# A change to a kernel

A Trainium2 kernel in raw Bass. Each change is traced through the code before it is run; then its result is given, and at the end why.

## The inputs

From the reference program:

~~~python
kernel_name = 'mk_macaron_d1_jaxref_r8_261d13'
~~~

The reference program's inputs, by name, type and shape:

~~~text
L0_attn_resid: float32 [4, 1024, 128]
L0_attn_W_Q: float32 [128, 16, 64]
L0_attn_W_K: float32 [128, 16, 64]
L0_attn_W_V: float32 [128, 16, 64]
L0_attn_W_out: float32 [64, 16, 128]
L0_attn_b_out: float32 [128]
L0_ffn_wqkv: float32 [2, 128, 1536]
L0_ffn_q_scale: float32 [2, 64]
L0_ffn_k_scale: float32 [2, 64]
L0_ffn_wo: float32 [2, 512, 128]
L0_ffn_ln_g: float32 [2, 128]
L0_ffn_ln_b: float32 [2, 128]
L0_ffn_w1: float32 [2, 128, 682]
L0_ffn_b1: float32 [2, 682]
L0_ffn_w2: float32 [2, 341, 128]
L0_ffn_b2: float32 [2, 128]
~~~

## The kernel

This version passes the check below. Parts that the changes do not touch are left out, as marked.

~~~python
from contextlib import ExitStack
import concourse.bass as bass
from concourse import mybir
F32 = mybir.dt.float32
BF16 = mybir.dt.bfloat16
F32R = mybir.dt.float32r
ACT = mybir.ActivationFunctionType
ALU = mybir.AluOpType
AX = mybir.AxisListType
P = 128
BANK = 512
GROUP = BANK // P
# ... lines 13 to 15 left out
def build_program(nc, x_in, wq_t, wk_t, wv, w_out, b_out, wqkv, qk_scale, wo, ln_g, ln_b,
                  w1, b1, w2, b2, rot_cos, rot_sin, local_mask, not_first, causal_mask, identity,
                  out):
    B, TOKENS, DIM = x_in.shape
    T = TOKENS // P
    DEPTH, _, INNER3 = wqkv.shape
    INNER = INNER3 // 3
    DH = qk_scale.shape[3]
    HEADS = INNER // DH
    PAIRS = HEADS // 2
    HID = w2.shape[1]
    HC = (HID + P - 1) // P
    HROWS = [min(P, HID - P * j) for j in range(HC)]
    NT = DEPTH * T
    W = P // 2
    AH = wq_t.shape[1]
    ADH = wq_t.shape[0]
    APAIRS = AH // 2
    CAUSAL_SCALE = float(ADH) ** -0.5
    assert DIM == P and DH == W and ADH == W and B * P == BANK and INNER == BANK
    with ExitStack() as ctx:
        def sb(name, shape, dt=F32, at=ctx):
            return at.enter_context(nc.sbuf_tensor(name, shape, dt))
# ... lines 39 to 41 left out
        ident = sb("ident", [P, P])
# ... lines 43 to 75 left out
        xn = sb("xn", [P, T, P])
        local = ExitStack()
        y = sb("y", [P, B, NT, P], at=local)
        h_hi = sb("h_hi", [P, 2, B, P + 4], F32R, at=local)
# ... lines 80 to 87 left out
        v_cur = sb("v_cur", [P, B, INNER], at=local)
# ... lines 89 to 104 left out
        xn_parts = sb("xn_parts", [P, 2, T * P], F32R, at=causal)
        m_sb = sb("m_sb", [P, 2, APAIRS, 2, P], F32R, at=causal)
        wv_hi = sb("wv_hi", [P, AH * ADH], F32R, at=causal)
        wv_lo = sb("wv_lo", [P, AH * ADH], F32R, at=causal)
        wout_sb = sb("wout_sb", [P, APAIRS, P], at=causal)
        ca_p = sb("ca_p", [P, 2, 2, T * P], at=causal)
# ... lines 111 to 125 left out
        ps_v = bank("ps_v")
        ps_t = bank("ps_t")
        ps_s = bank("ps_s", 2)
        ps_w = bank("ps_w")
# ... lines 130 to 137 left out
        names = """
            ln_stats ln_aggr ln_veps ln_rstd ln_out
            wqkv_hi wqkv_ready w1_hi w1_ready b1_folded b1_ready
            zeroed row_zeroed turned_in h_hi h_ready
            qk_made squared rot_cos rot_sin rotated summed clamped powered scaled
            q_turned k_turned q_ready k_ready s_made max_ready exp_done inverted
            p_lo_turned p_hi_turned pt_lo pt_hi v_made v_ready z_made z_normed z_turned z_ready
            o_made y1_ready
# ... lines 146 to 152 stand in the diff
        v_own = [sem(f"v_own{b}") for b in range(B)]
        v_prev = [sem(f"v_prev{b}") for b in range(B)]
        def wait(eng, s, n):
            if not isinstance(n, int) or n > 0:
                eng.wait_ge(s, n)
# ... lines 158 to 161 left out
        NU = NT * B
# ... lines 163 to 171 left out
        def unit(v):
            return 0 <= v < NU
        def tile(m):
            return 0 <= m < NT
        def pe_stack(pe, p):
            U, N = NU * p, NT * p
            def turn_in(i):
                if i < T:
                    pe.wait_ge(S["ln_out"], T * p + i + 1)
                else:
                    pe.wait_ge(S["y2_done"], N + i - T + 1)
                for b in range(B):
                    mm = pe.transpose(ps_w[:, P * b:P * b + P], y[:, b, i, :], ident[:])
                mm.then_inc(S["turned_in"], 1)
            def fold_bias():
                pe.wait_ge(const_loaded, CONSTS)
                for lay in range(DEPTH):
                    for c_ in range(2):
                        for j in range(HC):
                            at = (2 * lay + c_) * HC + j
                            cols = slice(HID * c_ + P * j, HID * c_ + P * j + HROWS[j])
                            mm = pe.matmul(ps_t[0:HROWS[j], at:at + 1], raw_w1(lay)[:, cols],
                                           b_col[:, lay:lay + 1], start=True, stop=True)
                mm.then_inc(S["b1_folded"], 1)
            for s in range(-1, SLOTS):
                i, k = divmod(s, B)
                lay = min(i, NT - 1) // T
                def project(dst, c_, b):
                    cols = slice(INNER * c_, INNER * c_ + INNER)
                    for n, (part_h, part_w) in enumerate(PARTS):
                        mm = pe.matmul(dst, (h_hi, h_lo)[part_h][:, i % 2, b, 0:P],
                                       (wqkv_hi, wqkv_lo)[part_w][:, lay, cols],
                                       start=(n == 0), stop=(n == len(PARTS) - 1))
                    return mm
# ... lines 206 to 216 left out
                def project_v():
                    wait(pe, S["v_ready"], U + s)
                    project(ps_v[:, :], 2, k).then_inc(S["v_made"], 1)
# ... lines 220 to 239 left out
                def project_out(v):
                    pe.wait_ge(S["z_ready"], U + v + 1)
                    for j in range(PAIRS):
                        mm = pe.matmul(ps_z[:, 0:P], z_t[:, j, :], wo_sb[:, v // B // T, j, :],
                                       start=(j == 0), stop=(j == PAIRS - 1))
                    mm.then_inc(S["o_made"], 1)
# ... lines 246 to 278 left out
                def values(v):
                    m, b = v // B, v % B
                    wait(pe, S["y1_ready"], U + v)
                    pe.wait_ge(S["v_ready"], U + v + 1)
                    pe.wait_ge(v_own[b], 16 * (N + m + 1))
                    wait(pe, v_prev[b], 16 * ((NT - 1) * p + m))
                    pe.wait_ge(S["pt_lo"], U + v + 1)
                    pe.wait_ge(S["pt_hi"], U + v + 1)
                    for h in range(HEADS):
                        for w in range(2):
                            mm = pe.matmul(ps_z[W * w:W * w + W, DH * h:DH * h + DH],
                                           probs_t[:, slot(h), W * w:W * w + W],
                                           (v_mix, v_cur)[w][:, b, DH * h:DH * h + DH],
                                           start=True, stop=True, skip_group_check=True)
                    mm.then_inc(S["z_made"], 1)
# ... lines 294 to 311 left out
                def widen(m, j):
# ... lines 313 to 323 left out
                    for c_, dst in enumerate(wide_banks(j)):
                        cols = slice(HID * c_ + P * j, HID * c_ + P * j + HROWS[j])
                        for n, (part_h, part_w) in enumerate(PARTS):
                            mm = pe.matmul(dst[0:HROWS[j], :], (w1_hi, w1_lo)[part_w][:, m // T, cols],
# ... lines 328 to 377 left out
        def wide_banks(j):
            return ((ps_qk[:, 0:BANK], ps_qk[:, BANK:2 * BANK]), (ps_t, ps_w),
                    (ps_s[:, 0:BANK], ps_s[:, BANK:2 * BANK]))[j]
        def act_stack(act, p):
            U, N = NU * p, NT * p
            sc = nc.scalar
            def place_tile(i):
# ... lines 385 to 391 stand in the diff
                        e = sc.copy(part[W:P, par, :, 0], part[W:P, 1 - par, :, P])
                    else:
                        e = sc.activation(part[W:P, par, :, 0], src[W:P, :, 0], ACT.Copy, scale=0.0)
                e.then_inc(S["h_hi"], 1)
            def split_rest():
                act.wait_ge(const_loaded, CONSTS)
                for lay in range(1, DEPTH):
                    for c_ in range(3):
                        cols = slice(INNER * c_, INNER * c_ + INNER)
# ... lines 401 to 405 left out
            for s in range(-1, SLOTS):
                i, k = divmod(s, B)
                def square():
                    act.wait_ge(S["qk_made"], U + s + 1)
                    wait(act, S["summed"], U + s)
                    sc.activation(sq[:, :, :, :], ps_qk[:, :], ACT.Square).then_inc(S["squared"], 1)
# ... lines 412 to 417 left out
                def p_out(v):
                    act.wait_ge(S["p_lo_turned"], U + v + 1)
                    sc.copy(probs_t[:, 0:GROUP, :], ps_t[:, :]).then_inc(S["pt_lo"], 1)
                    act.wait_ge(S["p_hi_turned"], U + v + 1)
                    sc.copy(probs_t[:, GROUP:HEADS, :], ps_w[:, :]).then_inc(S["pt_hi"], 1)
                def exponentials(v, half):
                    if half == 0:
                        act.wait_ge(S["max_ready"], U + v + 1)
                        wait(act, S["inverted"], U + v - 1)
                    for h in range(GROUP * half, GROUP * half + GROUP):
                        e = sc.activation(probs[:, h, :], ps_s[:, P * h:P * h + P], ACT.Exp,
# ... lines 429 to 440 stand in the diff
                def gelu(m, j):
                    act.wait_ge(S["gv_made"], HC * (N + m) + j + 1)
                    if j == 0:
                        wait(act, S["w2_made"], N + m)
                    sc.activation(u_t[0:HROWS[j], j, :], wide_banks(j)[1][0:HROWS[j], :], ACT.Gelu,
                                  bias=b1_col[0:HROWS[j], m // T, 1, j:j + 1]).then_inc(S["gelu_done"], 1)
                def z_out(v):
                    act.wait_ge(S["z_turned"], U + v + 1)
                    sc.copy(z_t[:, :, :], ps_z[:, :].rearrange("p (j t) -> p j t", j=PAIRS))\
                      .then_inc(S["z_ready"], 1)
                def heads_out():
                    act.wait_ge(S["m_made"], AH - 3)
                    for g, done in enumerate(("m_hi", "m_hi", "ca_pt_act", "ca_exp")):
                        src = (ps_qk, ps_s)[g // 2][:, BANK * (g % 2):BANK * (g % 2) + BANK]
                        sc.copy(m_sb[:, g // 2, GROUP * (g % 2):GROUP * (g % 2) + GROUP, 0, :],
                                src.rearrange("p (h k) -> p h k", h=GROUP)).then_inc(S[done], 1)
# ... lines 457 to 466 stand in the diff
                    exponentials(s - 2, 0)
                if k == 1 and tile(i - 2):
                    hidden_out(i - 2)
                if k == 2 and tile(i + 1):
# ... lines 471 to 478 stand in the diff
                if wide:
                    sc.activation(warm[:, 0:1], eps_t[:, 0:1], ACT.Gelu)
                    gelu(i - 2, 0)
                    gelu(i - 2, 1)
                if unit(s - 3):
                    z_out(s - 3)
                if wide:
                    gelu(i - 2, 2)
                    sc.activation(warm[:, 1:2], eps_t[:, 0:1], ACT.Exp)
                if p == 0 and s == NU + 4:
                    heads_out()
# ... lines 490 to 497 stand in the diff
            v.tensor_copy(ident_bf[:, :], ident[:, :])
            v.tensor_copy(cmask[:, :, :], probs[:, 3:5, :])
            v.tensor_copy(half_ident[:, :, :], probs[:, 5:7, :])
            v.tensor_copy(lmask[:, :, :], probs[:, 0:3, :]).then_inc(masks_ready, 1)
            dve.wait_ge(masks_ready, 1)
        def scale_tables(dve, lay):
            v = nc.vector
            half, tiles = DH // 2, slice(lay * T, lay * T + T)
# ... lines 506 to 513 left out
        def split_wqkv(dve, lay):
            for c_ in range(3):
                cols = slice(INNER * c_, INNER * c_ + INNER)
                dve.wait_ge(S["wqkv_hi"], 3 * lay + c_ + 1)
                nc.vector.tensor_tensor(wqkv_lo[:, lay, cols], raw_wqkv(lay, c_),
                                        wqkv_hi[:, lay, cols], ALU.subtract).then_inc(S["wqkv_ready"], 1)
        def split_w1(dve):
# ... lines 521 to 526 left out
            for lay in range(DEPTH):
                dve.wait_ge(S["w1_hi"], lay + 1)
                v.scalar_tensor_tensor(w1_lo[:, lay, :], raw_w1(lay), g_col[:, lay:lay + 1],
                                       w1_hi[:, lay, :], ALU.mult, ALU.subtract).then_inc(S["w1_ready"], 1)
# ... lines 531 to 548 left out
        def pool_enter(pool, p, t):
# ... lines 550 to 558 left out
            for b in range(B):
                st = g.tensor_scalar(y[:, b, t, :], x[:, b, t, :], ln_mv[:, b, 0:1], ln_rs[:, b:b + 1],
                                     ALU.subtract, ALU.mult)
            st.then_inc(S["ln_out"], 1)
        def dve_stack(dve, p):
            v = nc.vector
            U, N = NU * p, NT * p
# ... lines 566 to 574 stand in the diff
                    dve.wait_ge(S["exp_done"], U + u + 1)
                    wait(dve, S["z_normed"], U + u)
                    v.reciprocal(rinv[:, :], rsum[:, u % 2, :]).then_inc(S["inverted"], 1)
                def q_out(u):
                    dve.wait_ge(S["q_turned"], U + u + 1)
                    v.tensor_copy(q_t[:, u % 2, :, :], ps_t[:, :].rearrange("p (j t) -> p j t", j=PAIRS))\
                     .then_inc(S["q_ready"], 1)
# ... lines 582 to 587 left out
                def rotate_sin():
                    wait(dve, S["rotated"], U + s)
                    half = DH // 2
                    src = ps_qk[:, :].rearrange("p (c h d) -> p c h d", c=2, h=HEADS)
# ... lines 592 to 609 left out
                def row_max(u):
                    dve.wait_ge(S["s_made"], U + u + 1)
                    wait(dve, S["exp_done"], U + u - 1)
                    v.tensor_reduce(nmax[:, u % 2, :], ps_s[:, :].rearrange("p (h c) -> p h c", h=HEADS),
                                    AX.X, ALU.max, negate=True).then_inc(S["max_ready"], 1)
                def norm_z(u):
                    dve.wait_ge(S["z_made"], U + u + 1)
# ... lines 617 to 622 left out
                def hidden_stats(m):
                    dve.wait_ge(S["h2_copied"], h2_count(p, m))
                    dve.wait_ge(S["row_zeroed"], DEPTH * p + m // T + 1)
                    wait(dve, S["hn_ready"], N + m)
                    for b in range(B):
                        st = v.bn_stats(stats[:, b, :], h2[:, b, :])
                    st.then_inc(S["c_stats"], 1)
                    dve.wait_ge(S["c_stats"], N + m + 1)
                    v.memset(spare[:, :], 0.0)
                    for b in range(B):
                        st = v.bn_aggr(mv[:, b, :], stats[:, b, :])
                    st.then_inc(S["c_agg"], 1)
# ... lines 635 to 638 left out
                def gate(m, j):
                    dve.wait_ge(S["gelu_done"], HC * (N + m) + j + 1)
# ... lines 641 to 644 left out
                def add_ffn(m):
                    dve.wait_ge(S["w2_made"], N + m + 1)
# ... lines 647 to 651 left out
                def finish_tile(m):
                    t = into(m)
                    dve.wait_ge(S["y2_done"], N + m + 1)
# ... lines 655 to 665 left out
                def heads_rest():
                    for g, (ready, n, done) in enumerate((("m_hi", 1, "ca_x_added"), ("m_hi", 2, "ca_pt_dve"),
                                                          ("ca_pt_act", 1, "m_lo"), ("ca_exp", 1, "ca_z_ready"))):
                        dve.wait_ge(S[ready], n)
                        src = (ps_qk, ps_s)[g // 2][:, BANK * (g % 2):BANK * (g % 2) + BANK]
                        pairs = slice(GROUP * (g % 2), GROUP * (g % 2) + GROUP)
                        v.tensor_tensor(m_sb[:, g // 2, pairs, 1, :], src.rearrange("p (h k) -> p h k", h=GROUP),
                                        m_sb[:, g // 2, pairs, 0, :], ALU.subtract).then_inc(S[done], 1)
# ... lines 674 to 677 left out
                        scale_tables(dve, 0)
                    continue
                if unit(s - 3):
# ... lines 681 to 696 stand in the diff
                    hidden_rest(i - 2)
                if k == 2 and tile(i + 1):
                    place_rest(i + 1)
                if unit(s):
# ... lines 701 to 713 left out
                if p == 0 and s == NU + 5:
                    dve.wait_ge(S["wv_hi"], 1)
                    v.tensor_tensor(wv_lo[:, :], wv_raw, wv_hi[:, :], ALU.subtract).then_inc(S["wv_lo"], 1)
# ... lines 717 to 729 left out
        def pool_stack(pool, p):
            g = nc.gpsimd
            U, N = NU * p, NT * p
            for s in range(SLOTS):
# ... lines 734 to 759 left out
                def enter_causal(t):
# ... lines 761 to 768 left out
                    if t == T - 1:
                        st.then_inc(S["ca_xn"], 1)
# ... lines 771 to 783 left out
                if k == 2 and tile(i - 1) and (i - 1) % T == 0:
                    if p == 0:
                        pool.wait_ge(S["wqkv_ready"], 3 * DEPTH)
                    wait(pool, S["hn_ready"], N + i - 1)
                    pool.wait_ge(S["scaled"], U + s + 1)
                    g.memset(h2[0:1, :, W:P], 0.0).then_inc(S["row_zeroed"], 1)
                    pool.wait_ge(S["row_zeroed"], DEPTH * p + (i - 1) // T + 1)
        HALF = T // 2
        UNITS = 2 * T
# ... lines 793 to 797 left out
        def score_bank(i):
            return BANK * (i % 2) if i < HALF else 0
        def part_scale(g):
            return CAUSAL_SCALE if g < 2 else 1.0
        def start_bank(g):
            return (ps_s[:, 0:BANK], ps_s[:, BANK:2 * BANK], ps_v, ps_t, ps_w, ps_z,
# ... lines 804 to 827 stand in the diff
                    pe.wait_ge(S["ca_exp"], 1 + UNITS * n + 2 * (i - 1))
                elif tail:
                    pe.wait_ge(S["ca_exp"], 1 + UNITS * n)
# ... lines 831 to 840 left out
                for half in range(2):
                    for h in range(2):
                        r = slice(W * h, W * h + W)
                        mm = pe.matmul((ps_qk, ps_s)[h][:, at + P * i:at + P * i + P], half_ident[r, half, :],
                                       cmask[r, half, :], start=False, stop=(half == 1), skip_group_check=True)
                        if half:
                            mm.then_inc(S["ca_s"], 1)
            def turn(n, i, h):
                pe.wait_ge(S["ca_exp"], 1 + UNITS * n + 2 * i + h + 1)
                for g in range(groups(i)):
                    k = groups_before(i, h, g)
                    dst, read = ((ps_v, "ca_pt_dve"), (ps_t, "ca_pt_act"))[k % 2]
                    pe.wait_ge(S[read], 1 + EV * n + k // 2)
                    for kt in range(GROUP * g, min(i + 1, GROUP * g + GROUP)):
# ... lines 855 to 866 stand in the diff
                    for h in range(2):
                        mm = pe.matmul(ps_z[W * h:W * h + W, P * (i % HALF):P * (i % HALF) + P],
                                       va[:, pair // 2 % 2, kt, P * (pair % 2) + W * h:P * (pair % 2) + W * h + W], ca_pt[:, i % 2, h, kt, :],
                                       start=(kt == 0), stop=(kt == i), skip_group_check=True)
                mm.then_inc(S["ca_pv"], 1)
            def spread_inverses(n, half):
                pe.wait_ge(S["ca_rinv_ready"], 2 * n + half + 1)
                for i in range(HALF * half, HALF * half + HALF):
                    mm = pe.transpose(ps_w[:, P * (i % HALF):P * (i % HALF) + P],
                                      ca_rinv[:, i % HALF, :, :], ident[:])
                mm.then_inc(S["ca_r_made"], 1)
            def project_out(n, pair, half):
                pe.wait_ge(S["ca_z_ready"], 1 + 2 * n + half + 1)
                for i in range(HALF):
                    mm = pe.matmul(ps_w[:, P * i:P * i + P], ca_z[:, P * i:P * i + P],
                                   wout_sb[:, pair, :], start=True, stop=True)
                mm.then_inc(S["ca_o"], 1)
            def project(pair, g, dst=ps_w):
                for m, (part_m, part_x) in enumerate(PARTS):
                    mm = pe.matmul(dst[:, 0:BANK], m_sb[:, g // 2, pair, part_m, :],
                                   xn_parts[:, part_x, BANK * (g % 2):BANK * (g % 2) + BANK],
# ... lines 888 to 956 stand in the diff
                    pe.wait_ge(S["ca_x_added"], 1 + 2 * n)
                spread_inverses(n, 0)
# ... lines 959 to 993 stand in the diff
            def evacuate(n, i, h):
                for g in range(groups(i)):
                    k = groups_before(i, h, g)
                    if k % 2:
                        act.wait_ge(S["ca_pt"], 2 * EV * n + k + 1)
# ... lines 999 to 1031 stand in the diff
                exponential(n, par, 2, 1)
                if tail:
                    spread_out(n - 1, 1)
                evacuate(n, 1, 0)
                evacuate(n, 1, 1)
                exponential(n, par, 3, 0)
                exponential(n, par, 3, 1)
# ... lines 1039 to 1058 stand in the diff
            def q_rest(n, par, g, src=ps_w):
                dve.wait_ge(S["ca_q_hi"], 4 * n + g + 1)
                cols = slice(BANK * (g % 2), BANK * (g % 2) + BANK)
                v.scalar_tensor_tensor(qm[:, par, g // 2, 1, cols], src[:, 0:BANK], part_scale(g),
                                       qm[:, par, g // 2, 0, cols], ALU.mult, ALU.subtract)\
                 .then_inc(S["ca_q_ready"], 1)
            def evacuate(n, i, h):
                for g in range(groups(i)):
                    k = groups_before(i, h, g)
                    if k % 2 == 0:
                        dve.wait_ge(S["ca_pt"], 2 * EV * n + k + 1)
# ... lines 1070 to 1077 stand in the diff
                dve.wait_ge(S["ca_exp"], 1 + UNITS * n + UNITS // 2 * (half + 1))
                wait(dve, S["ca_r_made"], 1 + 2 * n + half)
                v.reciprocal(ca_inv[:, :, :], ca_rsum[:, par, HALF * half:HALF * half + HALF, :])\
                 .then_inc(S["ca_inverted"], 1)
                dve.wait_ge(S["ca_inverted"], 2 * n + half + 1)
                v.tensor_copy(ca_rinv[:, :, :, :], ca_inv[:, :, :].unsqueeze(3).broadcast_to([P, HALF, 2, W]))\
                 .then_inc(S["ca_rinv_ready"], 1)
            def z_out(n, half):
# ... lines 1086 to 1119 stand in the diff
                evacuate(n, 0, 0)
                evacuate(n, 0, 1)
                if tail:
                    z_out(n - 1, 1)
                row_max(n, par, 3, 0)
                row_max(n, par, 3, 1)
# ... lines 1126 to 1132 stand in the diff
                    q_rest(n + 1, 1 - par, 0)
                row_max(n, par, 4, 0)
                row_max(n, par, 4, 1)
                evacuate(n, 3, 0)
                evacuate(n, 3, 1)
                invert(n, par, 0)
# ... lines 1139 to 1146 stand in the diff
                    q_rest(n + 1, 1 - par, 2)
# ... lines 1148 to 1177 stand in the diff
                    st.then_inc(S["ca_xn"], 1)
                pool.wait_ge(S["ca_xn"], b + 1)
                g.tensor_tensor(x[:, b, :, :], x[:, b, :, :], bout_row[:, :].unsqueeze(1).broadcast_to([P, T, P]),
                                ALU.add).then_inc(S["ca_bias"], 1)
        tables = [(table[:, lay * T:lay * T + T, :, :], base.rearrange("(t p) c d -> p t c d", p=P))
                  for lay in range(DEPTH) for table, base in ((cos_t, rot_cos), (sin_t, rot_sin))]
        def load_rest(sp):
# ... lines 1185 to 1192 left out
            for dst, src in masks:
                sp.dma_start(dst, src).then_inc(mask_loaded, 16)
# ... lines 1195 to 1204 left out
            for dst, src in rest:
                sp.dma_start(dst, src).then_inc(const_loaded, 16)
        def sp_stack(sp, p):
            U, N = NU * p, NT * p
# ... lines 1209 to 1211 left out
            def load_heads():
                sp.wait_ge(S["z_made"], NU)
                for c_, src in enumerate((wq_t, wk_t)):
                    for r in range(2):
                        sp.dma_start(wqk_sb[W * r:W * r + W, c_, :, :],
                                     src.rearrange("k (j r) n -> k r j n", r=2)[:, r, :, :]).then_inc(wqk_loaded, 16)
# ... lines 1218 to 1341 left out
    pair = lambda a, b: np.concatenate([a, b], axis=1)
# ... lines 1343 to 1346 left out
    own, before = np.where(j <= i, 0.0, MASKED), np.where(j >= i, 0.0, MASKED)
# ... lines 1348 to 1385 left out
~~~

## The check

Each version is built for the chip and then run in the instruction-level simulator with its race detector on. The run must end, and the outputs must be finite and agree with the reference within bounds. A version can fail by a data race, a semaphore race, a deadlock, NaN or inf, wrong values, a read of memory that it has not written, or a refusal by the build. The simulator fills memory that was never written with NaN and refuses most reads of bytes that still belong to an earlier tile.

## Change 1, to the kernel above

~~~diff
--- before.py
+++ after.py
@@ -146,7 +146,7 @@
             h2_copied c_stats c_agg c_eps c_rstd hn_ready hn_turned hn_hi hn_ready_t
             gv_made gelu_done u_done w2_made y2_done
             m_made m_hi m_lo wv_hi wv_lo ca_stats ca_aggr ca_veps ca_rstd ca_xn ca_bias
-            ca_turned ca_xn_hi ca_xn_lo ca_proj ca_q_hi ca_q_ready ca_v_ready
+            ca_turned ca_xn_hi ca_xn_lo ca_proj ca_v_made ca_q_hi ca_q_ready ca_v_ready
             ca_s ca_max ca_exp ca_pt ca_pt_dve ca_pt_act ca_pv
             ca_inverted ca_rinv_ready ca_r_made ca_rt_ready ca_z_ready ca_o ca_x_added""".split()
         S = {n: sem(n) for n in names}
@@ -385,7 +385,7 @@
                 act.wait_ge(S["turned_in"], N + i + 1)
                 wait(act, S["h_ready"], N + i)
                 par, src = i % 2, ps_w[:, :].rearrange("p (b t) -> p b t", b=B)
-                sc.copy(h_hi[0:W, par, :, 0:P], src[0:W])
+                sc.copy(h_hi[0:W, par, :, 0:P], src[0:W]).then_inc(S["h_hi"], 1)
                 sc.copy(h_hi[W:P, par, :, 1:P + 1], src[W:P])
                 for part in (h_lo, h_hi):
                     if i % T:
@@ -429,12 +429,12 @@
                                           bias=nmax[:, v % 2, h:h + 1], accum_out=rsum[:, v % 2, h:h + 1])
                     if half:
                         e.then_inc(S["exp_done"], 1)
-                def v_out():
-                    act.wait_ge(S["v_made"], U + s + 1)
-                    if s >= B:
-                        act.wait_ge(S["z_made"], U + s - B + 1)
-                        act.wait_ge(v_prev[k], 16 * ((NT - 1) * p + i))
-                    sc.copy(v_cur[:, k, :], ps_v[:, :]).then_inc(S["v_ready"], 1)
+                def v_out(u):
+                    act.wait_ge(S["v_made"], U + u + 1)
+                    if u >= B:
+                        act.wait_ge(S["z_made"], U + u - B + 1)
+                        act.wait_ge(v_prev[u % B], 16 * ((NT - 1) * p + u // B))
+                    sc.copy(v_cur[:, u % B, :], ps_v[:, :]).then_inc(S["v_ready"], 1)
                 def hidden_out(m):
                     act.wait_ge(S["hn_turned"], N + m + 1)
                     sc.copy(hn_hi[:, :], ps_t[:, :]).then_inc(S["hn_hi"], 1)
@@ -457,10 +457,15 @@
                 if s < 0:
                     place_tile(0)
                     continue
-                if unit(s):
+                late = k in (0, 3)
+                if unit(s) and not late:
                     square()
                 if unit(s - 2):
                     k_out(s - 2)
+                if unit(s) and late:
+                    square()
+                if unit(s - 1):
+                    v_out(s - 1)
                 if unit(s - 3):
                     p_out(s - 3)
                 if unit(s - 2):
@@ -471,8 +476,6 @@
                     place_tile(i + 1)
                 if unit(s - 2):
                     exponentials(s - 2, 1)
-                if unit(s) and k == 0:
-                    v_out()
                 if p == 0 and s == 3:
                     split_rest()
                 wide = k == 3 and tile(i - 2)
@@ -490,8 +493,6 @@
                 if p == 0 and s == NU + 5:
                     act.wait_ge(wv_loaded, 16)
                     sc.copy(wv_hi[:, :], wv_raw).then_inc(S["wv_hi"], 1)
-                if unit(s) and k:
-                    v_out()
         def make_masks(dve):
             v = nc.vector
             dve.wait_ge(mask_loaded, MASKS)
@@ -566,9 +567,10 @@
             for s in range(-1, SLOTS):
                 i, k = divmod(s, B)
                 def place_rest(m):
-                    dve.wait_ge(S["h_hi"], N + m + 1)
                     par, src = m % 2, ps_w[:, :].rearrange("p (b t) -> p b t", b=B)
+                    dve.wait_ge(S["h_hi"], 2 * (N + m) + 1)
                     v.tensor_tensor(h_lo[0:W, par, :, 0:P], src[0:W], h_hi[0:W, par, :, 0:P], ALU.subtract)
+                    dve.wait_ge(S["h_hi"], 2 * (N + m) + 2)
                     v.tensor_tensor(h_lo[W:P, par, :, 1:P + 1], src[W:P], h_hi[W:P, par, :, 1:P + 1],
                                     ALU.subtract).then_inc(S["h_ready"], 1)
                 def invert(u):
@@ -681,16 +683,16 @@
                     invert(s - 3)
                 if unit(s - 2):
                     q_out(s - 2)
+                if k == 0 and tile(i - 2):
+                    hidden_stats(i - 2)
                 if unit(s):
                     rotate_cos()
                 if unit(s - 4):
                     add_attention(s - 4)
-                if k == 0 and tile(i - 2):
-                    hidden_stats(i - 2)
+                if unit(s - 2):
+                    row_max(s - 2)
                 if unit(s):
                     rotate_sin()
-                if unit(s - 2):
-                    row_max(s - 2)
                 if unit(s - 3):
                     norm_z(s - 3)
                 if k == 1 and tile(i - 2):
@@ -804,24 +806,29 @@
                     ps_qk[:, 0:BANK], ps_qk[:, BANK:2 * BANK])[g]
         EV = groups_before(T) // 2
         def causal(eng, start, pair_body, flush):
-            with eng.Fori(0, B) as b:
-                start(b, APAIRS * b)
-                for pair in range(APAIRS):
-                    pair_body(b, pair, APAIRS * b + pair, pair % 2, pair < APAIRS - 1, pair > 0)
-                flush(b, APAIRS * b + APAIRS)
-        def projected(n, pair, g):
-            return 1 + 6 * n + (2 if pair else 0) + g + 1
-        def v_groups(pair):
-            return 2 if pair < APAIRS - 2 else 0
-        def v_evacuated(n, pair):
-            return 2 * n + (4 if pair < APAIRS - 1 else 2)
+            start()
+            for n in range(LAST + 1):
+                pair_body(n, n % APAIRS, n % 2)
+            flush(LAST)
+        LAST = APAIRS * B - 1
+        def v_later(n):
+            couple = n // 2 + 1
+            if n % APAIRS < APAIRS - 2:
+                return couple, 2 * (n % 2)
+            return (couple, 0) if n % APAIRS == APAIRS - 1 and n < LAST else None
+        def v_finish(n):
+            return n // 2 if n and n % APAIRS == 0 else None
+        def enters(n):
+            return n // APAIRS + 1 if n % APAIRS == APAIRS - 2 and n < LAST - 1 else None
+        def v_asked(n):
+            return sum(2 for m in range(n) if v_later(m)) + 4 + sum(2 for m in range(n + 1) if v_finish(m) is not None)
         def pe_causal(pe):
             pe.wait_ge(S["y2_done"], NT)
             def scores(n, par, i, tail):
                 if i == 0:
                     pe.wait_ge(S["ca_q_ready"], 4 * n + 4)
                     if not tail:
-                        pe.wait_ge(S["ca_v_ready"], 2 * n + 4)
+                        pe.wait_ge(S["ca_v_ready"], 4)
                 if i >= HALF:
                     pe.wait_ge(S["ca_exp"], 1 + UNITS * n + 2 * i)
                 elif i >= 2:
@@ -855,12 +862,13 @@
                         mm = pe.transpose(dst[:, P * (kt % GROUP):P * (kt % GROUP) + P],
                                           ca_p[:, i % 2, h, P * kt:P * kt + P], ident[:])
                     mm.then_inc(S["ca_pt"], 1)
-            def values(n, pair, i):
+            def values(n, i):
+                pair = n % APAIRS
                 k = groups_before(i + 1)
                 pe.wait_ge(S["ca_pt_dve"], 1 + EV * n + (k + 1) // 2)
                 pe.wait_ge(S["ca_pt_act"], 1 + EV * n + k // 2)
                 if i == 0:
-                    pe.wait_ge(S["ca_v_ready"], 2 * n + (2 if pair % 2 else 4))
+                    pe.wait_ge(S["ca_v_ready"], 4 * (n // 2) + 4)
                 if i % HALF == 0:
                     pe.wait_ge(S["ca_z_ready"], 1 + 2 * n + i // HALF)
                 for kt in range(i + 1):
@@ -888,69 +896,86 @@
                                    start=(m == 0), stop=(m == len(PARTS) - 1))
                 mm.then_inc(S["ca_proj"], 1)
             def project_v(couple, g, dst=ps_w):
+                pairs = couple % (APAIRS // 2)
                 for kt in range(2 * g, 2 * g + 2):
                     for m, (part_x, part_w) in enumerate(PARTS):
                         mm = pe.matmul(dst[:, 2 * P * (kt % 2):2 * P * (kt % 2) + 2 * P],
                                        xn_parts[:, part_x, P * kt:P * kt + P],
-                                       (wv_hi, wv_lo)[part_w][:, 2 * P * couple:2 * P * couple + 2 * P],
+                                       (wv_hi, wv_lo)[part_w][:, 2 * P * pairs:2 * P * pairs + 2 * P],
                                        start=(m == 0), stop=(m == len(PARTS) - 1))
-                mm.then_inc(S["ca_proj"], 1)
-            def start(b, n):
-                pe.wait_ge(S["ca_exp"], 1 + UNITS * n)
-                pe.wait_ge(S["ca_z_ready"], 1 + 2 * n)
+                mm.then_inc(S["ca_v_made"], 1)
+            def turn_next(b, c):
                 pe.wait_ge(S["ca_xn"], b + 1)
+                for t in range(GROUP * c, GROUP * c + GROUP):
+                    mm = pe.transpose(ps_w[:, P * (t % GROUP):P * (t % GROUP) + P], xn[:, t, :], ident[:])
+                mm.then_inc(S["ca_turned"], 1)
+            def start():
+                pe.wait_ge(S["ca_exp"], 1)
+                pe.wait_ge(S["ca_z_ready"], 1)
+                pe.wait_ge(S["ca_xn"], 1)
                 for t in range(T):
                     mm = pe.transpose(ps_qk[:, P * t:P * t + P], xn[:, t, :], ident[:])
                 mm.then_inc(S["ca_turned"], 1)
-                pe.wait_ge(S["ca_xn_lo"], b + 1)
-                pe.wait_ge(S["ca_pt_dve"], 1 + EV * n)
-                pe.wait_ge(S["ca_pt_act"], 1 + EV * n)
+                pe.wait_ge(S["ca_xn_lo"], 1)
+                pe.wait_ge(S["ca_pt_dve"], 1)
+                pe.wait_ge(S["ca_pt_act"], 1)
                 for g in range(4):
                     project(0, g, start_bank(g))
-                pe.wait_ge(S["ca_x_added"], 1 + 2 * n)
+                pe.wait_ge(S["ca_x_added"], 1)
                 pe.wait_ge(S["wv_lo"], 1)
                 pe.wait_ge(heads_loaded, 16)
                 for g in range(4):
                     project_v(0, g, start_bank(4 + g))
-            def pair_body(b, pair, n, par, ahead, tail):
+            def pair_body(n, pair, par):
+                ahead, tail = n < LAST, n > 0
+                nxt = (pair + 1) % APAIRS
+                later, finish, enter = v_later(n), v_finish(n), enters(n)
                 scores(n, par, 0, tail)
                 scores(n, par, 1, tail)
+                if finish is not None:
+                    pe.wait_ge(S["ca_v_ready"], 4 * finish + 2)
+                    project_v(finish, 2)
                 if tail:
                     turn(n - 1, T - 1, 0)
+                    values(n - 1, T - 2)
                     turn(n - 1, T - 1, 1)
-                    values(n - 1, pair - 1, T - 2)
+                if finish is not None:
+                    pe.wait_ge(S["ca_v_ready"], 4 * finish + 3)
+                    project_v(finish, 3)
                 scores(n, par, 2, tail)
                 turn(n, 0, 0)
                 turn(n, 0, 1)
                 if tail:
-                    values(n - 1, pair - 1, T - 1)
-                    pe.wait_ge(S["ca_v_ready"], v_evacuated(n, pair))
+                    values(n - 1, T - 1)
+                    pe.wait_ge(S["ca_v_ready"], v_asked(n))
+                    if enters(n - 1):
+                        pe.wait_ge(S["ca_xn_lo"], 1 + 2 * enters(n - 1))
                     spread_inverses(n - 1, 1)
                 scores(n, par, 3, tail)
                 turn(n, 1, 0)
                 turn(n, 1, 1)
-                values(n, pair, 0)
+                values(n, 0)
                 if tail:
-                    project_out(n - 1, pair - 1, 1)
+                    project_out(n - 1, (pair - 1) % APAIRS, 1)
                 turn(n, 2, 0)
                 turn(n, 2, 1)
-                values(n, pair, 1)
+                values(n, 1)
                 if ahead:
                     if tail:
                         pe.wait_ge(S["ca_x_added"], 1 + 2 * n)
                     else:
-                        pe.wait_ge(S["ca_v_ready"], 2 * n + 4)
-                    project(pair + 1, 0)
+                        pe.wait_ge(S["ca_v_ready"], 4)
+                    project(nxt, 0)
                 scores(n, par, 4, tail)
                 turn(n, 3, 0)
                 turn(n, 3, 1)
-                values(n, pair, 2)
+                values(n, 2)
                 if ahead:
                     pe.wait_ge(S["ca_q_ready"], 4 * n + 5)
-                    project(pair + 1, 1)
+                    project(nxt, 1)
                 scores(n, par, 5, tail)
                 turn(n, 4, 0)
-                values(n, pair, 3)
+                values(n, 3)
                 if ahead:
                     pe.wait_ge(S["ca_q_ready"], 4 * n + 6)
                 else:
@@ -959,35 +984,41 @@
                 turn(n, 4, 1)
                 if ahead:
                     pe.wait_ge(S["ca_rt_ready"], 2 * n + 1)
-                    project(pair + 1, 2)
+                    project(nxt, 2)
                 scores(n, par, 6, tail)
                 turn(n, 5, 0)
-                values(n, pair, 4)
                 if ahead:
                     pe.wait_ge(S["ca_q_ready"], 4 * n + 7)
                 project_out(n, pair, 0)
+                values(n, 4)
                 turn(n, 5, 1)
                 if ahead:
                     pe.wait_ge(S["ca_x_added"], 1 + 2 * n + 1)
-                    project(pair + 1, 3)
+                    project(nxt, 3)
                 scores(n, par, 7, tail)
                 turn(n, 6, 0)
-                values(n, pair, 5)
-                if v_groups(pair):
+                values(n, 5)
+                if later:
                     pe.wait_ge(S["ca_q_ready"], 4 * n + 8)
-                    project_v(pair // 2 + 1, 2 * (pair % 2))
+                    project_v(later[0], later[1])
+                if enter:
+                    pe.wait_ge(S["ca_q_ready"], 4 * n + 8)
+                    turn_next(enter, 0)
                 turn(n, 6, 1)
-                if v_groups(pair):
-                    pe.wait_ge(S["ca_v_ready"], 2 * n + 5)
-                    project_v(pair // 2 + 1, 2 * (pair % 2) + 1)
-            def flush(b, n):
-                for h in range(2):
-                    turn(n - 1, T - 1, h)
-                values(n - 1, APAIRS - 1, T - 2)
-                values(n - 1, APAIRS - 1, T - 1)
-                pe.wait_ge(S["ca_x_added"], 1 + 2 * n - 1)
-                spread_inverses(n - 1, 1)
-                project_out(n - 1, APAIRS - 1, 1)
+                if later:
+                    pe.wait_ge(S["ca_v_ready"], 4 * later[0] + later[1] + 1)
+                    project_v(later[0], later[1] + 1)
+                if enter:
+                    pe.wait_ge(S["ca_xn_lo"], 2 * enter)
+                    turn_next(enter, 1)
+            def flush(n):
+                turn(n, T - 1, 0)
+                values(n, T - 2)
+                turn(n, T - 1, 1)
+                values(n, T - 1)
+                pe.wait_ge(S["ca_x_added"], 1 + 2 * n + 1)
+                spread_inverses(n, 1)
+                project_out(n, APAIRS - 1, 1)
             causal(pe, start, pair_body, flush)
         def act_causal(act):
             sc = nc.scalar
@@ -999,33 +1030,37 @@
                         k1 = min(i + 1, GROUP * g + GROUP)
                         sc.copy(ca_pt[:, i % 2, h, GROUP * g:k1, :], ps_t[:, 0:P * (k1 - GROUP * g)])\
                           .then_inc(S["ca_pt_act"], 1)
-            def q_out(n, pair, par, g, src=ps_w):
-                act.wait_ge(S["ca_proj"], projected(n, pair, g))
+            def q_out(n, par, g, src=ps_w):
+                act.wait_ge(S["ca_proj"], 1 + 4 * n + g + 1)
                 sc.activation(qm[:, par, g // 2, 0, BANK * (g % 2):BANK * (g % 2) + BANK], src[:, 0:BANK],
                               ACT.Copy, scale=part_scale(g)).then_inc(S["ca_q_hi"], 1)
             def spread_out(n, half):
                 act.wait_ge(S["ca_r_made"], 1 + 2 * n + half + 1)
                 sc.copy(ca_rt[:, :], ps_w[:, :]).then_inc(S["ca_rt_ready"], 1)
-            def start(b, n):
-                act.wait_ge(S["ca_turned"], 1 + b + 1)
+            def start():
+                act.wait_ge(S["ca_turned"], 2)
                 sc.copy(xn_parts[:, 0, :], ps_qk[:, :]).then_inc(S["ca_xn_hi"], 1)
                 for g in range(4):
-                    q_out(n, 0, 0, g, start_bank(g))
+                    q_out(0, 0, g, start_bank(g))
+            def enter_out(b, c):
+                act.wait_ge(S["ca_turned"], 2 * b + c + 1)
+                sc.copy(xn_parts[:, 0, BANK * c:BANK * c + BANK], ps_w[:, :]).then_inc(S["ca_xn_hi"], 1)
             def exponential(n, par, i, h):
                 act.wait_ge(S["ca_max"], UNITS * n + 2 * i + h + 1)
                 at, keys = score_bank(i), (i + 1) * P
                 sc.activation(ca_p[:, i % 2, h, 0:keys], (ps_qk, ps_s)[h][:, at:at + keys], ACT.Exp,
                               bias=ca_nmax[:, par, i, h:h + 1],
                               accum_out=ca_rsum[:, par, i, h:h + 1]).then_inc(S["ca_exp"], 1)
-            def pair_body(b, pair, n, par, ahead, tail):
+            def pair_body(n, pair, par):
+                ahead, tail, enter = n < LAST, n > 0, enters(n)
                 exponential(n, par, 0, 0)
                 if tail:
                     evacuate(n - 1, T - 1, 0)
                 exponential(n, par, 0, 1)
+                exponential(n, par, 1, 0)
+                exponential(n, par, 1, 1)
                 if tail:
                     evacuate(n - 1, T - 1, 1)
-                exponential(n, par, 1, 0)
-                exponential(n, par, 1, 1)
                 evacuate(n, 0, 0)
                 evacuate(n, 0, 1)
                 exponential(n, par, 2, 0)
@@ -1039,20 +1074,24 @@
                 evacuate(n, 2, 0)
                 evacuate(n, 2, 1)
                 if ahead:
-                    q_out(n + 1, pair + 1, 1 - par, 0)
+                    q_out(n + 1, 1 - par, 0)
                 for i in range(HALF, T):
                     evacuate(n, i - 1, 0)
                     exponential(n, par, i, 0)
-                    exponential(n, par, i, 1)
                     if i == 5:
                         spread_out(n, 0)
+                    if i == 7 and enter:
+                        enter_out(enter, 0)
+                    exponential(n, par, i, 1)
                     evacuate(n, i - 1, 1)
                     if ahead and i < 7:
-                        q_out(n + 1, pair + 1, 1 - par, i - 3)
-            def flush(b, n):
+                        q_out(n + 1, 1 - par, i - 3)
+                if enter:
+                    enter_out(enter, 1)
+            def flush(n):
                 for h in range(2):
-                    evacuate(n - 1, T - 1, h)
-                spread_out(n - 1, 1)
+                    evacuate(n, T - 1, h)
+                spread_out(n, 1)
             causal(act, start, pair_body, flush)
         def dve_causal(dve):
             v = nc.vector
@@ -1070,8 +1109,8 @@
                         k1 = min(i + 1, GROUP * g + GROUP)
                         v.tensor_copy(ca_pt[:, i % 2, h, GROUP * g:k1, :], ps_v[:, 0:P * (k1 - GROUP * g)])\
                          .then_inc(S["ca_pt_dve"], 1)
-            def v_out(n, pair, couple, g, at, src=ps_w):
-                dve.wait_ge(S["ca_proj"], projected(n, pair, 4 + at))
+            def v_out(couple, g, src=ps_w):
+                dve.wait_ge(S["ca_v_made"], 4 * couple + g + 1)
                 v.tensor_copy(va[:, couple % 2, 2 * g:2 * g + 2, :], src[:, 0:BANK])\
                  .then_inc(S["ca_v_ready"], 1)
             def invert(n, par, half):
@@ -1086,34 +1125,47 @@
                 dve.wait_ge(S["ca_rt_ready"], 2 * n + half + 1)
                 dve.wait_ge(S["ca_pv"], T * n + HALF * (half + 1))
                 v.tensor_tensor(ca_z[:, :], ps_z[:, :], ca_rt[:, :], ALU.mult).then_inc(S["ca_z_ready"], 1)
-            def x_add(b, n, half):
+            def x_add(n, half):
+                b = n // APAIRS
                 dve.wait_ge(S["ca_o"], 2 * n + half + 1)
                 dve.wait_ge(S["ca_bias"], b + 1)
                 dve.wait_ge(S["ca_x_added"], 1 + 2 * n + half)
-                tiles = x[:, bass.ds(b, 1), HALF * half:HALF * half + HALF, :]
+                tiles = x[:, b:b + 1, HALF * half:HALF * half + HALF, :]
                 v.tensor_tensor(tiles, tiles, ps_w[:, :], ALU.add).then_inc(S["ca_x_added"], 1)
-            def start(b, n):
-                dve.wait_ge(S["ca_xn_hi"], b + 1)
+            def start():
+                dve.wait_ge(S["ca_xn_hi"], 1)
                 v.tensor_tensor(xn_parts[:, 1, :], ps_qk[:, :], xn_parts[:, 0, :], ALU.subtract)\
                  .then_inc(S["ca_xn_lo"], 1)
                 for g in range(4):
-                    q_rest(n, 0, g, start_bank(g))
+                    q_rest(0, 0, g, start_bank(g))
                 for g in range(4):
-                    v_out(n, 0, 0, g, g, start_bank(4 + g))
+                    v_out(0, g, start_bank(4 + g))
+            def enter_rest(b, c):
+                dve.wait_ge(S["ca_xn_hi"], 2 * b + c)
+                cols = slice(BANK * c, BANK * c + BANK)
+                v.tensor_tensor(xn_parts[:, 1, cols], ps_w[:, :], xn_parts[:, 0, cols], ALU.subtract)\
+                 .then_inc(S["ca_xn_lo"], 1)
             def row_max(n, par, i, h):
                 dve.wait_ge(S["ca_s"], UNITS * n + 2 * i + h + 1)
                 at, keys = score_bank(i), (i + 1) * P
                 v.tensor_reduce(ca_nmax[:, par, i, h:h + 1], (ps_qk, ps_s)[h][:, at:at + keys],
                                 AX.X, ALU.max, negate=True).then_inc(S["ca_max"], 1)
-            def pair_body(b, pair, n, par, ahead, tail):
+            def pair_body(n, pair, par):
+                ahead, tail = n < LAST, n > 0
+                later, finish, enter = v_later(n), v_finish(n), enters(n)
                 row_max(n, par, 0, 0)
                 row_max(n, par, 0, 1)
+                if finish is not None:
+                    v_out(finish, 2)
                 if tail:
                     evacuate(n - 1, T - 1, 0)
                 row_max(n, par, 1, 0)
                 row_max(n, par, 1, 1)
                 if tail:
                     evacuate(n - 1, T - 1, 1)
+                if finish is not None:
+                    v_out(finish, 3)
+                if tail:
                     invert(n - 1, 1 - par, 1)
                 row_max(n, par, 2, 0)
                 row_max(n, par, 2, 1)
@@ -1126,7 +1178,7 @@
                 evacuate(n, 1, 0)
                 evacuate(n, 1, 1)
                 if tail:
-                    x_add(b, n - 1, 1)
+                    x_add(n - 1, 1)
                 evacuate(n, 2, 0)
                 evacuate(n, 2, 1)
                 if ahead:
@@ -1139,8 +1191,8 @@
                 if ahead:
                     q_rest(n + 1, 1 - par, 1)
                 row_max(n, par, 5, 0)
+                evacuate(n, 4, 0)
                 row_max(n, par, 5, 1)
-                evacuate(n, 4, 0)
                 z_out(n, 0)
                 evacuate(n, 4, 1)
                 if ahead:
@@ -1148,30 +1200,34 @@
                 row_max(n, par, 6, 0)
                 row_max(n, par, 6, 1)
                 evacuate(n, 5, 0)
-                x_add(b, n, 0)
+                x_add(n, 0)
                 evacuate(n, 5, 1)
                 if ahead:
                     q_rest(n + 1, 1 - par, 3)
                 row_max(n, par, 7, 0)
                 row_max(n, par, 7, 1)
                 evacuate(n, 6, 0)
-                if v_groups(pair):
-                    v_out(n + 1, pair + 1, pair // 2 + 1, 2 * (pair % 2), 0)
+                if later:
+                    v_out(later[0], later[1])
+                if enter:
+                    enter_rest(enter, 0)
                 evacuate(n, 6, 1)
-                if v_groups(pair):
-                    v_out(n + 1, pair + 1, pair // 2 + 1, 2 * (pair % 2) + 1, 1)
-            def flush(b, n):
+                if later:
+                    v_out(later[0], later[1] + 1)
+                if enter:
+                    enter_rest(enter, 1)
+            def flush(n):
                 for h in range(2):
-                    evacuate(n - 1, T - 1, h)
-                invert(n - 1, 1, 1)
-                z_out(n - 1, 1)
-                x_add(b, n - 1, 1)
+                    evacuate(n, T - 1, h)
+                invert(n, 1, 1)
+                z_out(n, 1)
+                x_add(n, 1)
             causal(dve, start, pair_body, flush)
         def pool_causal(pool):
             g = nc.gpsimd
             for b in range(B):
                 if b:
-                    pool.wait_ge(S["ca_turned"], 1 + b)
+                    pool.wait_ge(S["ca_turned"], 2 * b)
                     for t in range(T):
                         st = g.tensor_scalar(xn[:, t, :], x[:, b, t, :], ca_mv[:, b, t, 0:1],
                                              ca_rstd[:, b, t:t + 1], ALU.subtract, ALU.mult)
~~~

### Trace

**1. Hunks, in order.**
- Names: adds semaphore `ca_v_made`.
- `place_tile`/`place_rest`: `h_hi` now incremented twice per tile; DVE starts on `h_hi[0:W]` after the first increment; bank `ps_w`.
- `v_out(u)`: moved one step later on ACT; `v_cur`, `ps_v`, `v_made`, `v_ready`, `z_made`, `v_prev`. `square` goes behind `k_out` for k in (0, 3).
- DVE stack: `hidden_stats` goes before `rotate_cos`, `row_max` before `rotate_sin`.
- `causal`: `Fori` over b becomes an unrolled loop over n; new `v_later`, `v_finish`, `enters`, `v_asked`.
- PE causal: `turn_next`, `project_v` on `ca_v_made`, `finish` groups, `values(n-1, T-2)` before `turn(n-1, T-1, 1)`.
- ACT causal: `enter_out`; `evacuate(n-1, T-1, 1)` moves behind both `exponential(n, par, 1, h)`; `spread_out` and some exponentials reordered.
- DVE causal: `v_out(couple, g)`, `enter_rest`, `x_add` with static b, reordered evacuations.
- Pool: wait on `ca_turned` becomes `2 * b`.

**2. `h_hi`.** For tile m the increments run 2(N+m)+1 and 2(N+m)+2, both from ACT, whose queue is strict FIFO. DVE waits for exactly those two values. After the first, DVE reads `src[0:W]` of `ps_w` while ACT still reads `src[W:P]`. Is that a bank conflict? The Trainium skill's PSUM page says that different quadrants of one bank may be accessed together; partitions 0-63 and 64-127 are different quadrants. The SBUF partitions are disjoint too. Closed.

**3. `v_out(u)`.** With u = s-1, ACT waits `v_made` U+s, given by `project_v` of step s-1, and gives `v_ready` U+s, which `project_v` of step s awaits. The `z_made` wait is for unit s-5. Does PE run `project_v(s)` before the k turn of s-2, which would close a cycle through `k_out(s-2)`? The PE call order is in the lines left out, so this stays open. The same holds for `row_max` before `rotate_sin` and for `hidden_stats` before `rotate_cos`: the needed PE and Pool call orders are not printed.

**4. Sizes in the causal phase.** `heads_out` covers two banks of GROUP = 4 pairs per part, so APAIRS = 8. B = 4 from `B * P == BANK`. `project` takes two banks of `xn_parts`, so T = 8, HALF = 4, UNITS = 16, LAST = 31. Groups per row tile are 1 for i < 4 and 2 above, so there are 24 turns per pair and EV = 12.

**5. `ca_turned`, `ca_xn_hi`, `ca_xn_lo`.** The old wait `1 + b + 1` shows a base of 1 for `ca_turned`. `start` makes it 2; b=1 makes 3 and 4, b=2 makes 5 and 6. ACT waits `2*b + c + 1`: 3, 4, 5, 6. Pool waits 2, 4, 6: each means that the transposes of the previous batch have finished. `ca_xn_hi` is 1 after `start`; `enter_rest` waits 2b+c = 2, 3. `turn_next(1, 1)` waits `ca_xn_lo` 2, and n=7 waits 3. All agree.

**6. Value projections.** `v_later`: n=0 → (1,0), n=1 → (1,2), n=5 → (3,2), n=6 → None, n=7 → (4,0). `v_finish(8)` = 4, groups 2 and 3. `ca_v_made` therefore rises in the order 4·couple+g+1. At n=8 the waits are `ca_v_ready` 18, then 19, then `v_asked(8)` = 14+4+2 = 20. `values(8, 0)` waits 4·4+4 = 20. At n=1 `v_asked` is 2+4 = 6. `va` parity: couple 2 is written late in n=2, after `values(1, T-1)` in the same PE body. Consistent.

**7. `xn_parts` reuse.** At n=6 `turn_next(1, 0)` follows `project(7, 3)` on PE, and matmuls complete in program order, so ACT's overwrite comes after the last read for batch 0. Closed. `ca_proj` loses its value increments and its waits become 1+4n+g+1, four per pair: consistent.

**8. ACT reordering at the head of a pair.** The new ACT order, with n ≥ 1, is `exponential(n,par,0,0)`, `evacuate(n-1,T-1,0)`, `exponential(n,par,0,1)`, `exponential(n,par,1,0)`, `exponential(n,par,1,1)`, and only then `evacuate(n-1,T-1,1)`. The exponential writes `ca_p[:, i % 2, h, 0:keys]`. For i=1, h=1 that is `ca_p[:, 1, 1, 0:256]`. PE's `turn(n-1, 7, 1)` reads `ca_p[:, i % 2, h, P * kt:P * kt + P]`: `ca_p[:, 1, 1, 0:1024]`. The bytes are the same. What keeps the write behind the read?

Take n=1. The exponential's one wait is `ca_max` ≥ 16+2+1+1 = 20, from `row_max(1, par, 1, 1)`. That `row_max` waits only `ca_s` ≥ 20, from PE's `scores(1, par, 1)`. On PE both `scores` calls come before `turn(0, 7, 0)`, `values(0, 6)` and `turn(0, 7, 1)`. So this chain gives no order.

**9. Other chains.** ACT's earlier `evacuate(0, 7, 0)` handles the odd group: groups before row 7 number 20, so h=0 has k = 20, 21 and ACT waits `ca_pt` ≥ 22. That covers `turn(0, 7, 0)`, so `exponential(1, par, 1, 0)` on `ca_p[:, 1, 0]` is safe. For h=1 the groups are k = 22, 23, and ACT waits for 24 only in the moved evacuation. DVE's queue before `row_max(1, par, 1, 1)` holds `evacuate(0, 7, 0)`, k = 20, `ca_pt` ≥ 21; its k = 22 evacuation comes after. So no engine on the path has seen turn k = 22 or 23 finish.

In the old order `evacuate(n-1, T-1, 1)` preceded `exponential(n, par, 1, 0)`, and its wait on `ca_pt` 24 was the guard. PE's own wait in `turn`, `ca_exp` ≥ 1+14+1+1 = 17, is a lower bound and holds nothing back. Moving `values(n-1, T-2)` ahead of the second turn delays the read further.

**10. Remaining places.** `exponential(n,par,0,h)` writes `ca_p[:, 0]`, last read by `turn(n-1, 6, h)`, which ACT evacuated in the previous pair. Closed. `x_add` slices statically with b = n // 8. `spread_out(n, 0)` moved ahead of one exponential only advances `ca_rt_ready`.

**11. Weighing.** The open order questions of step 3 would be hangs in the first phase, but no printed line shows one. The printed lines do show an unordered pair: ACT writing `ca_p[:, 1, 1, 0:256]` at n=1 against PE reading it in `turn(0, 7, 1)`. No semaphore path exists on any schedule, so the race detector should report it; if the write lands first, the values are wrong as well. The forecast is a data race on `ca_p`.

Verdict before the run: it fails with a data race (chance of passing: 4 in 100).

### Result

The version failed with a data race.

~~~text
RaceCondition: Single-core race (core 0)
WRITE(ca_p) without proper synchronization with prior op READ(ca_p) which is PE instruction #5373, but this WRITE is only synchronized with PE instructions through #5358.
Prior Instruction I-7637 :  PE Matmult wait:S[ca_pt_dve]>=12 out=[dt.float32@ps_v_set:[[512, 128], [1, 128]]] in=[dt.float32@ident_set:[[128, 128], [1, 128]], dt.float32@ca_p_set+3072:[[4096, 128], [1, 128]]] start_tensor_calc=True stop_tensor_calc=True is_transpose=True tile_size=(128, 128) tile_position=(0, 0) 
Current Instruction I-27326 : ACT Activation wait:S[ca_max]>=20 out=[dt.float32@ca_p_set+3072:[[4096, 128], [1, 256]], dt.float32@ca_rsum_set+19:[[32, 128], [1, 1]]] in=[dt.float32@ps_s_set+512:[[1024, 128], [1, 256]], dt.float32@ca_nmax_set+19:[[32, 128], [1, 1]], 1, 0] func=ActivationFunctionType.Exp  update:S[ca_exp]++1
~~~

## Trying a fix

Step 8 found this fault. The write is ACT's `exponential(1, par, 1, 1)` with `S[ca_max]>=20`, and `ca_p_set+3072` is the slot that PE's `turn(0, 7, 1)` reads. ACT is ordered only through PE #5358, not #5373. Its `ca_pt` 24 wait must come first.

~~~diff
--- before.py
+++ after.py
@@ -1059,7 +1059,7 @@
                 exponential(n, par, 0, 1)
                 exponential(n, par, 1, 0)
-                exponential(n, par, 1, 1)
                 if tail:
                     evacuate(n - 1, T - 1, 1)
+                exponential(n, par, 1, 1)
                 evacuate(n, 0, 0)
                 evacuate(n, 0, 1)
~~~

ACT now waits for `ca_pt` 24 before `exponential(1, par, 1, 1)`, which covers both transposes of head 1; `exponential(n, par, 1, 0)` stays early behind `ca_pt` 22. No count changes. PE's `turn(0, 7, 1)` and the value groups beside it need nothing from the delayed exponential, so no cycle appears. In the row loop each slot's earlier reads are already awaited. The remaining risk is a hidden fault in the parts left out, which weighs little. Chance of passing: 89 in 100.

The patched version passed the check.

The run confirms that the moved wait closes the race and that the counts still let the program end; a chip was not tried. The patch cures the fault and gives up only the early start of the h=1 exponential; the h=0 one stays ahead. The forecast's "both transposes of head 1" is false: `turn(0, 7, 1)` makes eight transposes, in two groups of four. Its "must" is too strict as well: the write covers columns 0 to 255, which only the first group, k = 22, reads, so a wait for `ca_pt` 23 would have been enough. The other reordered hunks ran only together, so none is proven alone.

## Why change 1 failed

The rule that decides the case, that a read of a slot must be finished before another engine overwrites it, comes from the message. Before the change, the wait of `evacuate(n - 1, T - 1, 1)` stood ahead of both row-1 exponentials in ACT's queue. It was the only guard of the h=1 one; the h=0 one was also covered by the wait of `evacuate(n - 1, T - 1, 0)`. A chip would be exposed too: the Trainium skill's architecture page calls unsynchronised access to one memory a real hazard, and an early write would feed wrong probabilities to the transpose.

The trace in hindsight. The verdict was right, and steps 8 and 9 decided it.

Step 4 miscalls its count: 24 is the number of transpose groups per pair, which 16 `turn` calls make; EV = 12 stands. Step 10 is too strong in one word: the moved `spread_out(n, 0)` does not only advance `ca_rt_ready`, it also holds `exponential(n, par, 5, 1)` behind the `ca_r_made` wait; the patched version keeps that order and ends. Step 3 rested on left-out PE and Pool call orders and left a hang open; the patched version keeps those reorderings and ends, so the simulator shows no hang there.

To carry over. When a write to a reused slot is moved ahead of an evacuation on the same engine, check whether that evacuation's wait was the only proof that another engine had finished reading the slot. Do this for each half separately: here h=0 was still covered and h=1 was not.
